# A change to a kernel

A Trainium2 kernel in raw Bass. Each change is traced through the code before it is run; then its result is given, and at the end why.

## The inputs

The reference program's inputs, by name, type and shape:

~~~text
L0_attn_x: float32 [2, 2048, 128]
L0_attn_W_in: float32 [642, 128]
L0_attn_conv_w: float32 [384, 1, 4]
L0_attn_conv_b: float32 [384]
L0_attn_A_log: float32 [2]
L0_attn_dt_bias: float32 [2]
L0_attn_D_skip: float32 [2]
L0_attn_W_out: float32 [128, 256]
L0_ffn_w_gate: float32 [128, 8]
L0_ffn_w_noise: float32 [128, 8]
L0_ffn_Wd: float32 [8, 128, 64]
L0_ffn_bd: float32 [8, 64]
L0_ffn_Wu: float32 [8, 64, 128]
L0_ffn_bu: float32 [8, 128]
L1_attn_W_q: float32 [128, 128]
L1_ffn_router_w: float32 [8, 128]
L1_ffn_w1: float32 [8, 512, 128]
L1_ffn_b1: float32 [8, 512]
L1_ffn_w2: float32 [8, 128, 512]
L1_ffn_b2: float32 [8, 128]
~~~

## The kernel

This version passes the check below. Parts that the changes do not touch are left out, as marked.

~~~python
from contextlib import ExitStack
import concourse.bass as bass
from concourse import mybir
F32 = mybir.dt.float32
F32R = mybir.dt.float32r
I32 = mybir.dt.int32
U32 = mybir.dt.uint32
ALU = mybir.AluOpType
ACT = mybir.ActivationFunctionType
AX = mybir.AxisListType
P = 128
TILE = 512
CH = TILE // P
NT = 8
NB = 2
NCHUNK = NT * CH
H = 2
N = 64
TAPS = 4
HIST = TAPS - 1
NE = 8
# ... lines 22 to 25 left out
T = NT // NB * TILE
TC = T // P
BLK = 512
NCAP = T // BLK
NBK = 2 * T // BLK + NE - 1
# ... lines 31 to 39 left out
class Steps:
    def __init__(self, sem, per):
        self.sem, self.per = sem, per
    def begin(self, t, k=0):
        self.base, self.k = t * self.per, k
    def inc(self, ins):
        ins.then_inc(self.sem, 1)
        self.k += 1
    def wait(self, eng, back=0):
        eng.wait_ge(self.sem, self.base + self.k - back)
    def then(self, eng, op, *args, **named):
        if self.k:
            self.wait(eng)
        self.inc(op(*args, **named))
    def end(self):
        assert self.k == self.per, (self.sem, self.k, self.per)
# ... lines 56 to 61 left out
def advance(part, n):
    for _ in range(n):
        next(part, None)
# ... lines 65 to 101 left out
    ((MOE, 11, 3), (SSD, 5, 1)),
    ((SSD, 6, 1),),
    (),
# ... lines 105 to 112 stand in the diff
        if i == 0:
            after_first()
def in_round(table, i, b, stages):
# ... lines 116 to 124 left out
def build_kernel(nc, x, xT, W_inT, conv_w, conv_b, A_log, dt_bias, D_skip, W_outT, w_gate, WdT, bd,
                 Wu, bu, Wq, router_wT, w1T, w2T, bias, const, sel, pad, out, wd, cs_d, xs_d, ys_d, yc_d, dc_d):
    ctx = ExitStack()
    with ctx:
        def sb(name, shape, dt=F32):
            return ctx.enter_context(nc.sbuf_tensor(name, shape, dt))
        def bank(name):
            return ctx.enter_context(nc.psum_tensor(name, [P, 512], F32))
        def sem(name):
            return ctx.enter_context(nc.semaphore(name))
# ... lines 135 to 175 left out
        BC = [sb(f"BC{b}", [P, TILE]) for b in range(NB)]
# ... lines 177 to 182 left out
        E = sb("E", [P, H, CH, P])
# ... lines 184 to 199 left out
        x2T = xT_sb
# ... lines 201 to 208 left out
        half = sb("half", [P, CH])
        route = [sb(f"ra{n}", s) for n, s in
                 (("lg", [P, CH, NE]), ("m1", [P, CH]), ("m2", [P, CH]), ("key", [P, CH, NE]),
                  ("kmax", [P, CH]), ("oh1", [P, CH, NE]), ("oh2", [P, CH, NE]),
                  ("d", [P, CH]), ("e2", [P, CH]), ("g", [P, CH, NE]), ("sum", [P, CH]))]
        g16 = sb("g16", [P, CH, 2, 2 * NE], F32R)
        gT = sb("gT", [4 * NE, TILE], F32R)
# ... lines 216 to 222 stand in the diff
        lg, key, gz, oh1, oh2, rank = (sb(f"rb{n}", [P, TC, NE]) for n in ("lg", "key", "gz", "oh1", "oh2", "rank"))
        m1, m2, km, dd, e2, den = (sb(f"rb{n}", [P, TC]) for n in ("m1", "m2", "km", "d", "e2", "den"))
        LEAD = TC // 2
        sumA, sumB, sumC = (sb(f"sum{n}", [P, LEAD + TC, NE]) for n in "ABC")
# ... lines 227 to 232 stand in the diff
        ej = sb("ej", [P, NBK])
        kb = [sb(f"kb{b}", [P, NBK]) for b in range(NB)]
# ... lines 235 to 239 left out
        RH, RU, RY, RD, LAG = 4, 3, 6, 8, 2
        ORDER = tuple(range(NT))
# ... lines 242 to 260 left out
        ps = [bank(f"ps{i}") for i in range(8)]
        ps4 = [p[:, :].rearrange("p (c q) -> p c q", c=CH) for p in ps]
        up_bank, down_bank = (0, 1, 3), (2, 6)
        LATE = NT - 2
# ... lines 265 to 280 left out
        s_tap = Steps(sem("s_tap"), 9)
# ... lines 282 to 292 left out
        s_state = Steps(sem("s_state"), CH * H)
        s_yd, s_yg = sem("s_yd"), sem("s_yg")
        s_ln = {k: (Steps(sem(f"s_{k}"), (2 if k == "ln4" else 1) + CH + (CH - 1)),
# ... lines 296 to 307 left out
        s_ra, s_raexp = Steps(sem("s_ra"), 19), sem("s_rae")
        s_pad, s_wst = sem("s_pad"), sem("s_wst")
        s_rwc = sem("s_rwc")
        s_KIp, s_Gr, s_KI = sem("s_KIp"), sem("s_Gr"), sem("s_KI")
# ... lines 312 to 318 stand in the diff
        s_wup, s_wdown = [sem(f"s_wup{b}") for b in range(2)], [sem(f"s_wdown{b}") for b in range(2)]
        s_did0, s_did, s_gdif, s_gsel = sem("s_did0"), sem("s_did"), sem("s_gdif"), sem("s_gsel")
# ... lines 321 to 325 left out
        s_off, s_cst = Steps(sem("s_off"), 5), sem("s_cst")
# ... lines 327 to 329 left out
        block = ctx.enter_context(nc.Block())
        def kept(n):
# ... lines 332 to 338 stand in the diff
            return pe.matmul(dst, a_lo, b_hi, start=False, stop=stop)
        @block.sync
        def _(sp_):
# ... lines 342 to 356 left out
            def keep(t):
                sp_.wait_ge(s_w, 2 * (t + 1))
                sp_.dma_start(wd[t, :, :], wst[:, :, :].rearrange("p k q -> p (k q)").bitcast(F32)).then_inc(s_wst, 16)
            def tile(t, b):
# ... lines 361 to 369 left out
                if t >= 1:
                    sp_.wait_ge(s_ln["ln1"][0].sem, s_ln["ln1"][0].per * (t - 1) + 1)
# ... lines 372 to 390 left out
            def load_x(n):
                b, j = divmod(n, NBK)
                if j == 0:
                    sp_.wait_ge(s_rb.sem, s_rb.per * b + R_SCHED)
                    sp_.wait_ge(s_scat, 16 * 2 * TC * (b + 1))
# ... lines 396 to 480 left out
        def ln_stats(dve, k, t, src):
            st = s_ln[k][0]
            sets = len(stats[k])
            bn, mv, _ = stats[k][t % sets]
# ... lines 485 to 491 left out
            for c in range(CH):
                st.wait(dve, back=CH - 1)
                ins = nc.vector.bn_aggr(mv[:, c, :], bn[:, c, :])
# ... lines 495 to 500 left out
        def ln_pool(pool, k, t):
            sets = len(stats[k])
            (_, mv, rstd), sh = stats[k][t % sets], shift[k][t % sets]
            L, r, per = nc.gpsimd, s_ln[k][2], 4
# ... lines 505 to 507 left out
            L.tensor_scalar(rstd[:], mv[:, :, 1], EPS, None, ALU.add).then_inc(r, 1)
            L.tensor_scalar(sh[:], mv[:, :, 0], -1.0, None, ALU.mult).then_inc(r, 1)
            pool.wait_ge(r, per * t + 1)
            L.tensor_tensor(rstd[:], rstd[:], half[:], ALU.pow).then_inc(r, 1)
            pool.wait_ge(r, per * t + 3)
            L.tensor_tensor(sh[:], sh[:], rstd[:], ALU.mult).then_inc(r, 1)
        def ln_act(act, k, t, x):
            act.wait_ge(s_ln[k][2], 4 * (t + 1))
            for c in range(CH):
                ins = nc.scalar.activation(x[:, c, :], x[:, c, :], ACT.Identity,
                                           scale=stats[k][t % len(stats[k])][2][:, c:c + 1],
                                           bias=shift[k][t % len(stats[k])][:, c:c + 1])
            ins.then_inc(s_norm[k], 1)
        def twice(v):
            return v.unsqueeze(2).to_broadcast([P, CH, 2, NE])
        def over_e(v, n=CH):
            return v[:, :].unsqueeze(2).to_broadcast([P, n, NE])
        def over_c(v, n=CH):
            return v.unsqueeze(1).to_broadcast([P, n, NE])
        def router_dve(dve, t, logits, emptied):
            st = s_ra
            lg, m1, m2, key, kmax, oh1, oh2, d, e2, g, tot = route
            V = nc.vector
            st.begin(t)
            V.tensor_copy(lg[:], logits).then_inc(emptied, 1)
# ... lines 533 to 558 left out
            st.then(dve, V.tensor_tensor, oh2[:], oh2[:], over_e(e2), ALU.mult)
            yield
            st.then(dve, V.tensor_tensor, g[:], oh1[:], oh2[:], ALU.add)
            yield
            st.then(dve, V.tensor_tensor, g[:], g[:], over_e(tot), ALU.mult)
# ... lines 564 to 566 left out
            st.then(dve, V.tensor_tensor, g16[:, :, :, NE:2 * NE], twice(g[:]), g16[:, :, :, 0:NE].bitcast(F32),
                    ALU.subtract)
            yield
            st.end()
# ... lines 571 to 581 stand in the diff
                st.then(dve, V.tensor_tensor, key[:], src[:], over_e(m, TC), ALU.is_equal)
                yield
                st.then(dve, V.tensor_tensor, key[:], key[:], over_c(rev, TC), ALU.mult)
                yield
                st.then(dve, V.tensor_reduce, at, key[:], AX.X, ALU.max)
                yield
                st.then(dve, V.tensor_tensor, oh[:], key[:], at.unsqueeze(2).to_broadcast([P, TC, NE]),
                        ALU.is_equal)
                yield
            yield from first_of(lg, m1, kmax, oh1)
            st.then(dve, V.scalar_tensor_tensor, out=gz[:], in0=oh1[:], scalar=-3.0e38, in1=lg[:],
                    op0=ALU.mult, op1=ALU.add)
            yield
# ... lines 595 to 616 stand in the diff
            yield
# ... lines 618 to 626 stand in the diff
            yield
            st.then(dve, V.tensor_copy, cumA[:, 4:], nb[:])
            yield
# ... lines 630 to 632 left out
            st.then(dve, V.tensor_tensor, base[:], cumB[:, 4:], nb[:], ALU.subtract)
            yield
            st.then(dve, V.tensor_scalar, base[:], base[:], float(BLK), -1.0, ALU.mult, ALU.add)
            yield
# ... lines 637 to 648 stand in the diff
            yield
            st.then(dve, V.tensor_reduce, ej[:], le[:], AX.X, ALU.add)
# ... lines 651 to 657 left out
            st.then(dve, V.tensor_tensor, le[:], ej[:, :].unsqueeze(2).to_broadcast([P, NBK, NE]),
                    ecol.unsqueeze(1).to_broadcast([P, NBK, NE]), ALU.is_equal)
# ... lines 660 to 666 left out
        def sorter_act(act, b):
            act.wait_ge(s_rb.sem, s_rb.per * b + R_EXP2)
            nc.scalar.activation(e2[:], dd[:], ACT.Exp).then_inc(s_rbexp, 1)
            act.wait_ge(s_rb.sem, s_rb.per * b + R_GZ)
            nc.scalar.activation(gz[:], gz[:], ACT.Exp).then_inc(s_rbexp, 1)
        @block.tensor
        def _(pe):
# ... lines 674 to 687 left out
            def ssd(t, b, k):
                if k < H:
# ... lines 690 to 695 left out
                    for c in range(CH):
                        mm = pe.transpose(ps4[3][:, c, :], xs[b][:, h, c * P:(c + 1) * P], ident)
                    mm.then_inc(s_ssd, 1)
                elif k == 2:
                    pe.wait_ge(s_xdt, 2 * t + 2)
                    for c in range(CH):
                        mm = pe.transpose(ps4[3][:, c, 0:N], BC[b][0:N, c * P:(c + 1) * P],
                                          ident[0:N, 0:N])
                    mm.then_inc(s_ssd, 1)
# ... lines 705 to 707 left out
                    if t >= 1:
                        pe.wait_ge(s_ln["ln1"][0].sem, s_ln["ln1"][0].per * (t - 1) + LN_RES)
                    for c in range(CH):
                        q = slice(c * P, (c + 1) * P)
                        mm = pe.matmul(ps4[4][:, c, :], BC[b][0:N, q], C0[b][:, q], start=True, stop=True)
                    mm.then_inc(s_ssd, 1)
                elif k < 5:
                    h = k - 3
                    pe.wait_ge(s_Bw, 2 * t + h + 1)
                    if h == 0:
                        if t == 0:
                            pe.wait_ge(s_p0["act"], 4)
                        if t >= 1:
                            pe.wait_ge(s_state.sem, s_state.per * t)
# ... lines 722 to 725 left out
                    for c in range(CH):
                        mm = pe.matmul(ps4[2][0:N, c, :], Bw[:, h, c, :], xdt[:, h, c, :],
                                       start=True, stop=True)
                    mm.then_inc(s_ssd, 1)
                elif k < 7:
# ... lines 731 to 744 left out
                    for c in range(CH):
                        mm = pe.matmul(ps4[5][:, c, :], state[b][:, h, c, :], Cs[:, h, c * P:(c + 1) * P],
                                       start=False, stop=c == CH - 1, skip_group_check=True)
                    mm.then_inc(s_ssd, 1)
                elif k == 7:
# ... lines 750 to 753 left out
                    for c in range(CH):
                        for h in range(H):
                            mm = pe.matmul(ps4[4][:, c, :], yg[b][:, h, c * P:(c + 1) * P],
# ... lines 757 to 759 left out
            def moe(t, b, k):
                if k == 1:
# ... lines 762 to 764 left out
                    for c in range(CH):
                        mm = pe.transpose(A4[:, c, :], x1[b][:, c, :], ident)
                    mm.then_inc(s_moe, 1)
                elif k == 2:
# ... lines 769 to 771 left out
                    for c in range(CH):
                        mm = pe.matmul(B[:, c * NE:(c + 1) * NE], x1T[:, c * P:(c + 1) * P], wgate_sb[:],
                                       start=True, stop=True)
                    mm.then_inc(s_moe, 1)
# ... lines 776 to 787 left out
                elif k == 6:
                    pe.wait_ge(s_ra.sem, s_ra.per * (t + 1))
                    pe.wait_ge(s_moeA, 6 * t + A_H2)
                    for c in range(CH):
                        mm = pe.transpose(A4[0:4 * NE, c, :], g16[:, c, :, :].rearrange("p k e -> p (k e)").bitcast(F32), ident)
                    mm.then_inc(s_moe, 1)
# ... lines 794 to 801 left out
                elif k in (9, 10):
# ... lines 803 to 806 left out
                    for c in (0, 1) if k == 9 else (2, 3):
# ... lines 808 to 810 left out
                        mm = pe.matmul(ps4[5][:, c, :], gT[:, q], bu_r[:], start=False, stop=True)
                    if k == 10:
                        mm.then_inc(s_moeO, 1)
            def tail(t, b, k):
                if k == 1:
                    pe.wait_ge(s_norm["ln2"], t + 1)
                    pe.wait_ge(s_ln["ln1"][0].sem, s_ln["ln1"][0].per * min(t + 2, NT))
                    pe.wait_ge(s_M, 2 * min(t + 3, NT))
                    pe.wait_ge(s_state.sem, s_state.per * min(t + 3, NT))
                    if t < LATE:
                        for c in range(CH):
                            mm = pe.transpose(ps4[4][:, c, :], x2[:, c, :], ident)
                        mm.then_inc(s_tail, 1)
                    for c in range(CH):
                        mm = pe.matmul(ps[2 if t < LATE else 5][:, 0:P], x2[:, c, :], x2[:, c, :], start=c == 0,
                                       stop=c == CH - 1)
                    mm.then_inc(s_tail, 1)
                    if t >= LATE:
                        pe.wait_ge(s_G, t + 1)
                        for c in range(CH):
                            mm = pe.transpose(ps4[5][:, c, :], x2[:, c, :], ident)
                        mm.then_inc(s_tail, 1)
            def attention(b, bank, part):
                if part == 0:
# ... lines 835 to 841 left out
                    pe.matmul(bank[:, 0:P], Wq_sb[:], G[b][:], start=True, stop=True)
                    pe.matmul(bank[:, P:P + NE], G[b][:], rwc[:], start=True, stop=True).then_inc(s_KIp, 1)
                else:
# ... lines 845 to 865 stand in the diff
                          start=False, stop=True)
                pe.matmul(bank[:, TC * NE:(TC + 1) * NE], ones, sumC[:, LEAD + TC - 1, :], start=True, stop=True
                          ).then_inc(s_rank, 1)
            def turn_x(n):
                pe.wait_ge(s_xg[n % 2], 16 * (n // 2 + 1))
                if n == 0:
                    pe.wait_ge(s_x2T, LATE)
                    pe.wait_ge(s_ln["ln1"][0].sem, s_ln["ln1"][0].per * NT)
# ... lines 874 to 876 left out
                for c in range(CH):
                    mm = pe.transpose(ps4[4][:, c, :], xg[n % 2][:, c, 0:P], ident)
                mm.then_inc(s_xt, 1)
            def turn_y(n):
# ... lines 881 to 885 left out
                for c in range(CH):
                    mm = pe.transpose(ps4[5][:, c, :], yT[n % 2][:, c * P:(c + 1) * P], ident)
                mm.then_inc(s_yt, 1)
            def up(q):
# ... lines 890 to 894 left out
                if q == 0:
                    pe.wait_ge(s_rb.sem, s_rb.per)
# ... lines 897 to 902 left out
            def down(q):
                n, f = divmod(q, FT)
                pe.wait_ge(s_hhi, q + 1)
                if f == 0:
                    pe.wait_ge(s_wdown[n % 2], 16 * (n // 2 + 1))
                    if n == 0:
                        pe.wait_ge(s_G, LATE)
                        pe.wait_ge(s_state.sem, s_state.per * NT)
# ... lines 911 to 919 left out
            def experts():
# ... lines 921 to 925 left out
                for q in range(last):
                    n, f = divmod(q, FT)
# ... lines 928 to 930 left out
                        turn_x(n + 2)
                    if q == QA:
# ... lines 933 to 953 stand in the diff
                    for f, *a in calls:
                        f(*a)
                    ahead(i, g)
            def time_steps():
                pe.wait_ge(s_in0, 16 * 6)
                for n in range(NCHUNK):
                    mm = pe.matmul(ps[7][:, n * H:(n + 1) * H], xT_sb[:, n // CH, (n % CH) * P:(n % CH + 1) * P],
                                   Win_sb[:, 640:642], start=True, stop=True)
                mm.then_inc(s_p0["pe"], 1)
# ... lines 963 to 967 left out
                pe.matmul(ps[5][:, 0:H * NCHUNK], ones, flat, start=True, stop=True).then_inc(s_p0["pe"], 1)
# ... lines 969 to 976 left out
        def _(act):
            S = nc.scalar
            def split(t, b, k):
# ... lines 980 to 986 left out
                if k == 0:
                    if t >= 1:
                        act.wait_ge(s_tap.sem, s_tap.per * t)
# ... lines 990 to 992 left out
            def front(t, b, k):
                if k < 3:
# ... lines 995 to 997 left out
                    S.activation(acc[:, k, :], ps[(b + k) % 2][:, :], ACT.Identity,
                                 scale=convw_sb[:, k, HIST:TAPS], bias=convb_sb[:, k:k + 1])
                    S.activation(raw[:, k, HIST:], ps[(b + k) % 2][:, :], ACT.Copy).then_inc(s_raw, 1)
# ... lines 1001 to 1011 left out
                if 2 <= k < 5:
                    i = k - 2
                    act.wait_ge(s_tap.sem, s_tap.per * t + (TAPS - 1) * (i + 1))
# ... lines 1015 to 1020 left out
                if k >= 5:
# ... lines 1022 to 1025 left out
                    S.activation(wst[:, 2 * (k - 5), :], wraw[:, k - 5, :], ACT.Copy).then_inc(s_whi, 1)
            def ssd(t, b, k):
                if k < H:
# ... lines 1029 to 1033 left out
                    for c in range(CH):
                        ins = S.activation(E[:, k, c, :], rows[b][:, c, k, :], ACT.Relu, scale=-1.0,
                                           bias=cur[b][:, c, k, K_CS:K_CS + 1])
                    ins.then_inc(s_cs, 1)
                    S.activation(Cs[:, k, :].rearrange("p (c q) -> p c q", c=CH), rows[b][0:N, :, k, :], ACT.Exp)
                    act.wait_ge(s_cs, 2 * t + k + 1)
                    S.activation(E[:, k, :, :], E[:, k, :, :], ACT.Exp, scale=-1.0).then_inc(s_exp, 1)
            A, B = ps[6], ps[7]
            def moe(t, b, k):
                if k == 0:
                    ln_act(act, "ln1", t, x1[b])
                elif k == 1:
# ... lines 1046 to 1049 left out
                    S.activation(x1T[:], A[:, :], ACT.Copy).then_inc(s_moeA, 1)
                    S.activation(x1T_hi[:], A[:, :], ACT.Copy).then_inc(s_x1hi, 1)
# ... lines 1052 to 1060 left out
                elif k == 6:
                    act.wait_ge(s_moe, 11 * t + E_GT)
                    S.activation(gT[:], A[0:4 * NE, :], ACT.Copy).then_inc(s_moeA, 1)
            def tail(t, b, k):
                if k == 0:
                    ln_act(act, "ln2", t, x2)
                else:
                    act.wait_ge(s_tail, 2 * t + (1 if t < LATE else 2))
                    S.activation(x2T[:, t, :], ps[4 if t < LATE else 5][:, :], ACT.Copy).then_inc(s_x2T, 1)
# ... lines 1070 to 1082 stand in the diff
                    ins = S.activation(x3[b][:, 2 * i + k, 0:P], xp[:, g % 4, k, 0:P], ACT.Identity,
                                       scale=rstd3[:, at], bias=shift3[:, at])
                ins.then_inc(s_ln3n, 1)
            def split_x(n):
# ... lines 1087 to 1091 left out
                S.activation(xe_hi[n % 2], ps[4][:, :], ACT.Copy).then_inc(s_xehi, 1)
# ... lines 1093 to 1099 left out
            def experts():
                split_x(0)
                split_x(1)
                for q in range(NB * NBK * FT):
                    n, f = divmod(q, FT)
                    b, j = divmod(n, NBK)
                    bank = ps[up_bank[q % RU]]
                    if f == 0 and j == 0:
                        act.wait_ge(s_rb.sem, s_rb.per * (b + 1))
# ... lines 1109 to 1112 left out
                    S.activation(h1[q % RH], bank[:, :], ACT.Relu, bias=bsel[b][:, j, f:f + 1]
# ... lines 1114 to 1116 left out
                    S.activation(h1_hi[q % RH], bank[:, :], ACT.Relu, bias=bsel[b][:, j, f:f + 1]
                                 ).then_inc(s_hhi, 1)
                    if f == 0 and n >= 1:
                        out_y(n - 1)
                    if f == 2 and n + 2 < NB * NBK:
# ... lines 1122 to 1128 stand in the diff
                        ln_act(act, "ln4", r, o_sb[r % 4])
                out_y(NB * NBK - 1)
# ... lines 1131 to 1137 stand in the diff
                if (i, g) == (NT, 6):
                    sorter_act(act, 0)
            def round_(i, b):
# ... lines 1141 to 1144 left out
            def time_steps():
                act.wait_ge(s_in0, 16 * 6)
                S.activation(expA[:], small_sb[:, 0, :], ACT.Exp).then_inc(s_p0["act"], 1)
                act.wait_ge(s_absv, 1)
                S.activation(sp[1][:], sp[1][:], ACT.Exp, scale=-1.0).then_inc(s_p0["act"], 1)
# ... lines 1150 to 1152 left out
                S.activation(cols[:, :, :, K_CS], ps6v, ACT.Copy).then_inc(s_p0["act"], 1)
                S.activation(cols[:, :, :, K_TOT], ps5v, ACT.Copy).then_inc(s_p0["act"], 1)
                act.wait_ge(s_p0["pe"], 3)
                S.activation(csT[:], ps[4][0:H * NCHUNK, P:2 * P], ACT.Copy).then_inc(s_csT, 1)
                act.wait_ge(s_p0["dve"], 2)
                S.activation(cols[:, :, :, K_REST], cols[:, :, :, K_REST], ACT.Exp).then_inc(s_p0["act"], 1)
                S.activation(cols[:, :, :, K_TOT], cols[:, :, :, K_TOT], ACT.Exp).then_inc(s_p0["act"], 1)
# ... lines 1160 to 1167 left out
        def _(dve):
# ... lines 1169 to 1220 left out
            def ssd(t, b, k):
# ... lines 1222 to 1273 left out
                elif k == 8:
# ... lines 1275 to 1278 left out
                    if t >= 2:
                        dve.wait_ge(s_moe, 11 * (t - 2) + E_XT)
                        dve.wait_ge(s_ln["ln2"][0].sem, s_ln["ln2"][0].per * (t - 2) + LN_RES)
# ... lines 1282 to 1326 left out
            def attention(b, bank):
                dve.wait_ge(s_KIp, 2 * b + 1)
                V.tensor_tensor(KR[b][:, 0:P], bank[:, 0:P], ident, ALU.add)
                V.tensor_copy(Gr[:], bank[:, P:P + NE]).then_inc(s_Gr, 1)
                yield
            def attention2(b, bank):
                dve.wait_ge(s_KIp, 2 * b + 2)
                V.tensor_tensor(KR[b][:, P:P + NE], bank[:, P + NE:P + 2 * NE], rwc[:], ALU.add
                                ).then_inc(s_KI, 1)
                yield
            def stats3(g):
                s_ln3.begin(g)
                dve.wait_ge(s_pev, g + 1)
                for k in range(2):
                    s_ln3.inc(V.bn_stats(bn3[:, 2 * g + k, :], xp[:, g % 4, k, 0:P]))
                    yield
                for k in range(2):
                    s_ln3.wait(dve, back=1)
                    ins = V.bn_aggr(mv3[:, 2 * g + k, :], bn3[:, 2 * g + k, :])
                    if k == 0:
                        s_ln3.inc(ins)
                    else:
# ... lines 1349 to 1370 stand in the diff
            def dest(n):
                b, j = divmod(n, NBK)
                dve.wait_ge(s_xg[n % 2], 16 * (n // 2 + 1))
                dve.wait_ge(s_rb.sem, s_rb.per * (b + 1))
# ... lines 1375 to 1409 left out
            def finish(u):
                b, i = divmod(u, NT // NB)
# ... lines 1412 to 1417 left out
                st.inc(V.tensor_tensor(o, y[:, 0, :, :], x3[b][:, CH * i:CH * (i + 1), 0:P], ALU.add))
                yield
                st.wait(dve)
                st.inc(V.tensor_tensor(o, o, y[:, 1, :, :], ALU.add))
# ... lines 1422 to 1428 stand in the diff
                    weave(dest(n))
                for q in range(NB * NBK * FT):
                    n, f = divmod(q, FT)
                    i = q % RH
                    dve.wait_ge(s_hhi, q + 1)
                    V.tensor_tensor(h1_lo[i], h1[i], h1_hi[i].bitcast(F32), ALU.subtract
# ... lines 1435 to 1440 left out
                    if q == QA:
                        weave(attention(1, ps[7]))
                    if q == QA + 1:
# ... lines 1444 to 1450 stand in the diff
                    if n in SUM_AT:
                        if f == 0:
# ... lines 1453 to 1459 stand in the diff
                if (i, g) == (NT, 0):
                    yield from attention2(0, ps[0])
# ... lines 1462 to 1471 stand in the diff
                for g, calls in enumerate(in_round(DVE_ROUND, i, b, (None, front, ssd, moe, tail))):
                    urgent = [({front: FRONT, ssd: SSD, moe: MOE, tail: TAIL}[f], a[-1]) in URGENT
# ... lines 1474 to 1476 left out
            def time_steps():
# ... lines 1478 to 1481 left out
                do(V.tensor_tensor(bu_lo[:], bu_sb[:], bu_hi[:].bitcast(F32), ALU.subtract))
# ... lines 1483 to 1485 left out
                V.memset(half[:], -0.5).then_inc(s_prep, 1)
# ... lines 1487 to 1525 left out
        def _(pool):
            L = nc.gpsimd
# ... lines 1528 to 1533 left out
            def decays(t, b):
# ... lines 1535 to 1537 left out
                if t >= 2:
                    pool.wait_ge(s_exp, 2 * (t - 1))
                    pool.wait_ge(s_state.sem, s_state.per * (t - 1))
                L.tensor_copy(cur[b][:], cols[:, CH * t:CH * (t + 1), :, :]).then_inc(s_cur, 1)
            def parts(src, hi, lo, hisem, losem, n):
                L.tensor_copy(hi, src).then_inc(hisem, 1)
                pool.wait_ge(hisem, n)
                L.tensor_tensor(lo, src, hi.bitcast(F32), ALU.subtract).then_inc(losem, 1)
            def front(t, b, k):
# ... lines 1547 to 1549 left out
                elif k >= 5:
                    pool.wait_ge(s_whi, 2 * t + k - 4)
                    L.tensor_tensor(wst[:, 2 * (k - 5) + 1, :], wraw[:, k - 5, :],
                                    wst[:, 2 * (k - 5), :].bitcast(F32), ALU.subtract).then_inc(s_w, 1)
            def ssd(t, b, k):
                if k < H:
# ... lines 1556 to 1561 left out
                    L.tensor_tensor(Cs[:, h, :], C0[b][:], Cs[:, h, :], ALU.mult).then_inc(s_Cs, 1)
# ... lines 1563 to 1570 left out
            def moe(t, b, k):
                if k == 1:
# ... lines 1573 to 1575 left out
                    L.tensor_tensor(x1T_lo[:], x1T[:], x1T_hi[:].bitcast(F32), ALU.subtract
                                    ).then_inc(s_x1lo, 1)
                elif k == 11:
                    ln_pool(pool, "ln2", t)
            def between():
# ... lines 1581 to 1605 stand in the diff
                    pool.wait_ge(s_ln3n, TC // 2 * (b + 1))
                    pool.wait_ge(s_rb.sem, s_rb.per * b + R_POS)
                for i in range(lo, hi):
                    c, k = divmod(i, 2)
                    L.indirect_dma_start(xs_d[b][:, :], bass.IndirectOffsetOnAxis(ap=pos[b][:, k, c:c + 1], axis=0),
                                         x3[b][:, c, :], None).then_inc(s_scat, 16)
            def put_c(m):
                pool.wait_ge(s_yc[m % 4], 32 * (m // 4 + 1))
                for c in range(CH):
                    L.indirect_dma_start(ys_d[1][:, :], bass.IndirectOffsetOnAxis(ap=dc[m % 4][:, c:c + 1], axis=0),
                                         yc[m % 4][:, c, :], None).then_inc(s_ysc[m % 4], 16)
            def get_y(lo, hi):
# ... lines 1618 to 1620 left out
                for i in range(lo, hi):
                    u, at = divmod(i, 2 * CH)
                    k, c = divmod(at, CH)
                    at = CH * u + c
                    L.indirect_dma_start(yl[u][:, k, c, :], None, ys_d[0],
# ... lines 1626 to 1633 stand in the diff
                get_y(3 * 2 * CH, 4 * 2 * CH)
                for u in range(1, NT // NB):
                    ln_pool(pool, "ln4", u)
                for m in range(UNITS):
                    put_c(m)
                for u in range(NT // NB, NT):
# ... lines 1640 to 1648 stand in the diff
                for g, calls in enumerate(in_round(POOL_ROUND, i, b, (split, front, ssd, moe, None))):
                    for f, *a in calls:
# ... lines 1651 to 1727 left out
~~~

## The check

Each version is built for the chip and then run in the instruction-level simulator with its race detector on. The run must end, and the outputs must be finite and agree with the reference within bounds. A version can fail by a data race, a semaphore race, a deadlock, NaN or inf, wrong values, a read of memory that it has not written, or a refusal by the build. The simulator fills memory that was never written with NaN and refuses most reads of bytes that still belong to an earlier tile.

## Change 1, to the kernel above

~~~diff
--- before.py
+++ after.py
@@ -105,8 +105,8 @@
 )
 URGENT = ((MOE, 11), (SSD, 0), (SSD, 1), (SSD, 2), (SSD, 3), (SSD, 4), (SSD, 5), (SSD, 6), (TAIL, 1))
 QA = 0
-PREP = tuple(QA + 2 + (3 * i + 1) // 2 for i in range(NCHUNK // 4))
-QS = PREP[-1] + 5
+PREP = tuple(QA + i for i in (3, 4, 5, 9, 10, 11, 12, 13))
+QS = QA
 def rounds(do, after_first):
     for i in range(NT + 3):
         do(i, i % 2)
@@ -216,7 +216,7 @@
         Gr = sb("Gr", [P, NE])
         rwc = sb("rwc", [P, NE])
         KR = [sb(f"KR{b}", [P, P + NE]) for b in range(NB)]
-        xp = sb("xp", [P, 4, 2, P + NE])
+        xp = sb("xp", [P, 4, 2, P])
         bn3, mv3 = sb("bn3", [P, NB * TC, 6]), sb("mv3", [P, NB * TC, 2])
         rstd3, shift3 = sb("rstd3", [P, NB * TC]), sb("shift3", [P, NB * TC])
         x3 = [sb(f"x3{b}", [P, TC, ROW]) for b in range(NB)]
@@ -227,6 +227,7 @@
         pos = [sb(f"pos{b}", [P, 2, TC], U32) for b in range(NB)]
         posf = sb("posf", [P, 2, TC])
         full = sb("full", [P, NE, NCAP])
+        count = sb("count", [P, NE])
         nb, base = sb("nb", [P, NE]), sb("base", [P, NE])
         cumA, cumB = sb("cumA", [P, 4 + NE]), sb("cumB", [P, 4 + NE])
         le = sb("le", [P, NBK, NE])
@@ -312,7 +313,7 @@
         s_pre, s_pev = sem("s_pre"), sem("s_pev")
         s_ln3, s_ln3v, s_ln3r, s_ln3n = Steps(sem("s_ln3"), 3), sem("s_ln3v"), sem("s_ln3r"), sem("s_ln3n")
         s_lg = sem("s_lg")
-        s_rb, s_rbexp = Steps(sem("s_rb"), 45), sem("s_rbe")
+        s_rb, s_rbexp = Steps(sem("s_rb"), 49), sem("s_rbe")
         s_rank = sem("s_rank")
         s_scat = sem("s_scat")
         s_xg = [sem(f"s_xg{b}") for b in range(2)]
@@ -332,7 +333,7 @@
             if n < NBK:
                 return s_yst[n % RY], 16 * (n // RY + 1)
             return s_cst, 32 * (n - NBK + 1)
-        R_EXP2, R_GZ, R_SUM, R_POS, R_SCHED = 12, 13, 23, 37, 42
+        R_SUM, R_RANK, R_EXP2, R_GZ, R_POS, R_SCHED = 17, 29, 35, 36, 41, 46
         def mm3(pe, dst, a_hi, a_lo, b_hi, b_lo, start=True, stop=True):
             pe.matmul(dst, a_hi, b_hi, start=start, stop=False)
             pe.matmul(dst, a_hi, b_lo, start=False, stop=False)
@@ -571,11 +572,13 @@
         def router_act(act, t):
             act.wait_ge(s_ra.sem, s_ra.per * t + 12)
             nc.scalar.activation(route[8][:], route[7][:], ACT.Exp).then_inc(s_raexp, 1)
-        def sorter_dve(dve, b, psr):
+        def sorter_dve(dve, b, psl, psr):
             st, V = s_rb, nc.vector
             st.begin(b)
-            dve.wait_ge(s_lg, TC // 2 * (b + 1))
-            st.inc(V.tensor_reduce(m1[:], lg[:], AX.X, ALU.max))
+            dve.wait_ge(s_lg, b + 1)
+            st.inc(V.tensor_copy(lg[:], psl[:, 0:TC * NE].rearrange("p (c e) -> p c e", c=TC)))
+            yield
+            st.then(dve, V.tensor_reduce, m1[:], lg[:], AX.X, ALU.max)
             yield
             kmax = x3[b][:, :, P]
             def first_of(src, m, at, oh):
@@ -595,22 +598,6 @@
             st.then(dve, V.tensor_reduce, m2[:], gz[:], AX.X, ALU.max)
             yield
             yield from first_of(gz, m2, km[:, :], oh2)
-            st.then(dve, V.tensor_tensor, dd[:], m2[:], m1[:], ALU.subtract)
-            yield
-            st.then(dve, V.tensor_tensor, gz[:], lg[:], over_e(m1, TC), ALU.subtract)
-            yield
-            dve.wait_ge(s_rbexp, 2 * (b + 1))
-            st.then(dve, V.tensor_reduce, den[:], gz[:], AX.X, ALU.add)
-            yield
-            st.then(dve, V.scalar_tensor_tensor, out=den[:], in0=den[:], scalar=1e-9, in1=e2[:],
-                    op0=ALU.mult, op1=ALU.add)
-            yield
-            st.then(dve, V.tensor_scalar, den[:], den[:], 1.0, None, ALU.add)
-            yield
-            st.then(dve, V.reciprocal, x3[b][:, :, P + 2], den[:])
-            yield
-            st.then(dve, V.tensor_tensor, x3[b][:, :, P + 3], e2[:], x3[b][:, :, P + 2], ALU.mult)
-            yield
             def shifted(v, n):
                 return v[:, LEAD - n:LEAD + TC - n, :]
             st.then(dve, V.tensor_tensor, shifted(sumA, 0), oh1[:], oh2[:], ALU.add)
@@ -618,9 +605,14 @@
             for src, dst, n in ((sumA, sumB, 1), (sumB, sumC, 2), (sumC, sumB, 4), (sumB, sumC, 8)):
                 st.then(dve, V.tensor_tensor, shifted(dst, 0), shifted(src, 0), shifted(src, n), ALU.add)
                 yield
+            st.then(dve, V.tensor_tensor, dd[:], m2[:], m1[:], ALU.subtract)
+            yield
+            st.then(dve, V.tensor_tensor, gz[:], lg[:], over_e(m1, TC), ALU.subtract)
+            yield
             dve.wait_ge(s_rank, b + 1)
-            count = psr[:, TC * NE:(TC + 1) * NE]
-            st.then(dve, V.tensor_tensor, full[:], count.unsqueeze(2).to_broadcast([P, NE, NCAP]),
+            st.then(dve, V.tensor_copy, count[:], psr[:, TC * NE:(TC + 1) * NE])
+            yield
+            st.then(dve, V.tensor_tensor, full[:], count[:, :].unsqueeze(2).to_broadcast([P, NE, NCAP]),
                     steps.unsqueeze(1).to_broadcast([P, NE, NCAP]), ALU.is_gt)
             yield
             st.then(dve, V.tensor_reduce, nb[:], full[:], AX.X, ALU.add)
@@ -637,12 +629,30 @@
             st.then(dve, V.tensor_tensor, rank[:], psr[:, 0:TC * NE].rearrange("p (c e) -> p c e", c=TC),
                     over_c(base[:, :], TC), ALU.add)
             yield
-            for k, oh, tmp in ((0, oh1, key), (1, oh2, gz)):
-                st.then(dve, V.tensor_tensor, tmp[:], oh[:], rank[:], ALU.mult)
-                yield
-                st.then(dve, V.tensor_reduce, posf[:, k, :], tmp[:], AX.X, ALU.add)
+            for k, oh in ((0, oh1), (1, oh2)):
+                st.then(dve, V.tensor_tensor, key[:], oh[:], rank[:], ALU.mult)
+                yield
+                st.then(dve, V.tensor_reduce, posf[:, k, :], key[:], AX.X, ALU.add)
                 yield
             st.then(dve, V.tensor_copy, pos[b][:], posf[:])
+            yield
+            scale = rstd3[:, TC * b:TC * (b + 1)]
+            dve.wait_ge(s_ln3r, 4 * TC // 4 * (b + 1))
+            st.then(dve, V.tensor_tensor, dd[:], dd[:], scale, ALU.mult)
+            yield
+            st.then(dve, V.tensor_tensor, gz[:], gz[:], scale.unsqueeze(2).to_broadcast([P, TC, NE]), ALU.mult)
+            yield
+            dve.wait_ge(s_rbexp, 2 * (b + 1))
+            st.then(dve, V.tensor_reduce, den[:], gz[:], AX.X, ALU.add)
+            yield
+            st.then(dve, V.scalar_tensor_tensor, out=den[:], in0=den[:], scalar=1e-9, in1=e2[:],
+                    op0=ALU.mult, op1=ALU.add)
+            yield
+            st.then(dve, V.tensor_scalar, den[:], den[:], 1.0, None, ALU.add)
+            yield
+            st.then(dve, V.reciprocal, x3[b][:, :, P + 2], den[:])
+            yield
+            st.then(dve, V.tensor_tensor, x3[b][:, :, P + 3], e2[:], x3[b][:, :, P + 2], ALU.mult)
             yield
             st.then(dve, V.tensor_tensor, le[:], jcol.unsqueeze(2).to_broadcast([P, NBK, NE]),
                     cumB[:, 4:].unsqueeze(1).to_broadcast([P, NBK, NE]), ALU.is_ge)
@@ -845,21 +855,32 @@
                     pe.wait_ge(s_Gr, b + 1)
                     pe.matmul(bank[:, P + NE:P + 2 * NE], Wq_sb[:], Gr[:], start=True, stop=True
                               ).then_inc(s_KIp, 1)
+            def logits(b, bank):
+                pe.wait_ge(s_KI, b + 1)
+                for c in range(TC):
+                    u = NT // NB * b + c // CH
+                    mm = pe.matmul(bank[:, c * NE:(c + 1) * NE],
+                                   x2T[:, u, (c % CH) * P:(c % CH + 1) * P], KR[b][:, P:P + NE], start=True, stop=True)
+                mm.then_inc(s_lg, 1)
             def half(g, bank, lag):
                 b, i = divmod(g, TC // 2)
-                if i < lag:
+                if i < 2:
                     pe.wait_ge(s_KI, b + 1)
-                else:
+                if i >= lag:
                     pe.wait_ge(s_pev, g + 1 - lag)
+                if i == (1, 0)[b]:
+                    pe.wait_ge(s_rb.sem, s_rb.per * b + 1)
+                if b == 1 and i == 3:
+                    pe.wait_ge(s_rb.sem, s_rb.per + R_RANK)
                 for k in range(2):
                     c = 2 * i + k
                     u = NT // NB * b + c // CH
-                    mm = pe.matmul(bank[:, k * (P + NE):(k + 1) * (P + NE)],
-                                   x2T[:, u, (c % CH) * P:(c % CH + 1) * P], KR[b][:], start=True, stop=True)
+                    mm = pe.matmul(bank[:, k * P:(k + 1) * P],
+                                   x2T[:, u, (c % CH) * P:(c % CH + 1) * P], KR[b][:, 0:P], start=True, stop=True)
                 mm.then_inc(s_pre, 1)
             def ranks(b, bank):
                 pe.wait_ge(s_rb.sem, s_rb.per * b + R_SUM)
-                pe.wait_ge(s_pev, TC // 2 * (b + 1))
+                pe.wait_ge(s_pev, TC // 2 * (b + 1) if b == 0 else TC // 2 + 3)
                 rows = bank[:, 0:TC * NE]
                 pe.matmul(rows, tri, sumA[:, LEAD:, :].rearrange("p c e -> p (c e)"), start=True, stop=False)
                 pe.matmul(rows, ones, sumC[:, LEAD - 1:LEAD + TC - 1, :].rearrange("p c e -> p (c e)"),
@@ -933,21 +954,25 @@
                         attention(1, ps[7], 0)
                     if q == QA + 1:
                         attention(1, ps[7], 1)
+                    if q == QA + 2:
+                        logits(1, ps[7])
                     if q in PREP:
                         half(TC // 2 + PREP.index(q), ps[7], 1)
                     down(q)
                     if f == 2 and n > 0:
                         turn_y(n - 1)
-                    if q == QS + 5:
+                    if q == QS + 6:
                         ranks(1, ps[7])
                 turn_y(NB * NBK - 1)
             def ahead(i, g):
                 if (i, g) in ((NT - 1, 6), (NT - 1, 7)):
                     attention(0, ps[0], g - 6)
+                if (i, g) == (NT, 0):
+                    logits(0, ps[0])
                 if i == NT and g < 4:
                     for k in (0, 1):
-                        half(2 * g + k, ps[k], 2)
-                if (i, g) == (NT, 7):
+                        half(2 * g + k, ps[1 - k], 2)
+                if (i, g) == (NT, 4):
                     ranks(0, ps[0])
             def round_(i, b):
                 for g, calls in enumerate(in_round(PE_ROUND, i, b, (None, front, ssd, moe, tail))):
@@ -1070,13 +1095,12 @@
             def keep(g, bank):
                 act.wait_ge(s_pre, g + 1)
                 if g >= 4:
-                    act.wait_ge(s_lg, g - 3)
                     act.wait_ge(s_ln3n, g - 3)
-                S.activation(xp[:, g % 4, :, :], bank[:, 0:2 * (P + NE)].rearrange("p (k q) -> p k q", k=2),
+                S.activation(xp[:, g % 4, :, :], bank[:, 0:2 * P].rearrange("p (k q) -> p k q", k=2),
                              ACT.Copy).then_inc(s_pev, 1)
             def norm(g):
                 b, i = divmod(g, TC // 2)
-                act.wait_ge(s_ln3r, 4 * (g + 1))
+                act.wait_ge(s_ln3r, 4 * (g // 2 + 1))
                 act.wait_ge(s_pev, g + 1)
                 for k in range(2):
                     at = slice(2 * g + k, 2 * g + k + 1)
@@ -1122,7 +1146,7 @@
                         split_x(n + 2)
                     if q in PREP:
                         keep(TC // 2 + PREP.index(q), ps[7])
-                    if q == QS + 2:
+                    if q == QS + 17:
                         sorter_act(act, 1)
                     if n - 2 in SUM_AT and f == 2:
                         r = TURN[SUM_AT[n - 2]]
@@ -1131,7 +1155,7 @@
             def ahead(i, g):
                 if i == NT and g < 4:
                     for k in (0, 1):
-                        keep(2 * g + k, ps[k])
+                        keep(2 * g + k, ps[1 - k])
                 if i == NT and 1 <= g < 5:
                     for k in (0, 1):
                         norm(2 * (g - 1) + k)
@@ -1349,22 +1373,13 @@
                         ins.then_inc(s_ln3v, 1)
                     yield
                 s_ln3.end()
-            def logits3(g):
-                i = g % (TC // 2)
-                dve.wait_ge(s_ln3r, 4 * (g + 1))
-                dve.wait_ge(s_pev, g + 1)
-                V.tensor_tensor(lg[:, 2 * i:2 * i + 2, :], xp[:, g % 4, :, P:P + NE],
-                                rstd3[:, 2 * g:2 * g + 2].unsqueeze(2).to_broadcast([P, 2, NE]), ALU.mult
-                                ).then_inc(s_lg, 1)
-                yield
             def places():
-                count = ps[7][:, TC * NE:(TC + 1) * NE]
                 s_off.begin(0)
                 s_off.inc(V.scalar_tensor_tensor(out=le[:], in0=jcol.unsqueeze(2).to_broadcast([P, NBK, NE]), scalar=float(BLK),
                                                  in1=base[:, :].unsqueeze(1).to_broadcast([P, NBK, NE]), op0=ALU.mult,
                                                  op1=ALU.subtract))
                 s_off.then(dve, V.tensor_scalar, le[:], le[:], -1.0, 0.0, ALU.add, ALU.max)
-                s_off.then(dve, V.tensor_tensor, le[:], le[:], count.unsqueeze(1).to_broadcast([P, NBK, NE]), ALU.min)
+                s_off.then(dve, V.tensor_tensor, le[:], le[:], count[:, :].unsqueeze(1).to_broadcast([P, NBK, NE]), ALU.min)
                 s_off.then(dve, V.tensor_reduce, ej[:], le[:], AX.X, ALU.add)
                 s_off.then(dve, V.tensor_copy, place[:], ej[:])
                 s_off.end()
@@ -1422,7 +1437,7 @@
                 yield
                 yield from ln_stats(dve, "ln4", r, o)
             def experts():
-                sort = sorter_dve(dve, 1, ps[7])
+                sort = sorter_dve(dve, 1, ps[7], ps[7])
                 done = None
                 for n in range(2):
                     low_x(n)
@@ -1444,7 +1459,7 @@
                         weave(attention2(1, ps[7]))
                     if q - 1 in PREP:
                         weave(stats3(TC // 2 + PREP.index(q - 1)))
-                    advance(sort, {0: 7, 1: 6, 3: 4, 4: 6, 6: 4, 7: 4, 8: 4, 9: 4, 10: 4, 11: 4}.get(q - QS, 0))
+                    advance(sort, {3: 6, 4: 6, 5: 5, 7: 12, 8: 5, 16: 2, 17: 5, 18: 4, 19: 4}.get(q - QS, 0))
                     if q == FT * NBK // 2:
                         dve.wait_ge(s_rb.sem, 2 * s_rb.per)
                         places()
@@ -1453,7 +1468,7 @@
                             done = finish(SUM_AT[n])
                         advance(done, (0, 2, 4, 4)[f])
                 take_y(NB * NBK - 1)
-            sort0 = sorter_dve(dve, 0, ps[0])
+            sort0 = sorter_dve(dve, 0, ps[0], ps[0])
             def ahead(i, g):
                 if (i, g) == (NT - 1, 7):
                     yield from attention(0, ps[0])
@@ -1462,10 +1477,7 @@
                 if i == NT and 1 <= g < 5:
                     for k in (0, 1):
                         yield from stats3(2 * (g - 1) + k)
-                if i == NT and 2 <= g < 6:
-                    for k in (0, 1):
-                        yield from logits3(2 * (g - 2) + k)
-                for _ in range({(NT, 6): 13, (NT, 7): 10, (NT + 1, 0): 14, (NT + 1, 1): 9, (NT + 1, 2): 2}.get((i, g), 0)):
+                for _ in range({(NT, 0): 1, (NT, 1): 4, (NT, 2): 6, (NT, 3): 6, (NT, 5): 12, (NT, 6): 7, (NT, 7): 5, (NT + 1, 2): 5, (NT + 1, 3): 3}.get((i, g), 0)):
                     next(sort0, None)
                     yield
             def round_(i, b):
@@ -1581,25 +1593,22 @@
                 pool.wait_ge(s_in, 16 * 10)
                 parts(Wd_sb, Wd_hi[:], Wd_lo[:], s_wd0, s_wd, 1)
                 decays(0, 0)
-            def norm3(g):
-                b, i = divmod(g, TC // 2)
-                at = slice(2 * g, 2 * g + 2)
-                pool.wait_ge(s_ln3v, g + 1)
+            def norm3(v):
+                at, b = slice(4 * v, 4 * v + 4), 4 * v // TC
+                pool.wait_ge(s_ln3v, 2 * (v + 1))
                 L.tensor_scalar(rstd3[:, at], mv3[:, at, 1], EPS, None, ALU.add).then_inc(s_ln3r, 1)
                 L.tensor_scalar(shift3[:, at], mv3[:, at, 0], -1.0, None, ALU.mult).then_inc(s_ln3r, 1)
-                pool.wait_ge(s_ln3r, 4 * g + 1)
-                L.tensor_tensor(rstd3[:, at], rstd3[:, at], half[:, 0:2], ALU.pow).then_inc(s_ln3r, 1)
-                pool.wait_ge(s_ln3r, 4 * g + 3)
+                pool.wait_ge(s_ln3r, 4 * v + 1)
+                L.tensor_tensor(rstd3[:, at], rstd3[:, at], half[:, 0:4], ALU.pow).then_inc(s_ln3r, 1)
+                pool.wait_ge(s_ln3r, 4 * v + 3)
                 L.tensor_tensor(shift3[:, at], shift3[:, at], rstd3[:, at], ALU.mult).then_inc(s_ln3r, 1)
                 if b == 1:
-                    pool.wait_ge(s_ln3r, 4 * (g + 1))
-                    L.tensor_tensor(lg[:, 2 * i:2 * i + 2, :], xp[:, g % 4, :, P:P + NE],
-                                    rstd3[:, at].unsqueeze(2).to_broadcast([P, 2, NE]), ALU.mult).then_inc(s_lg, 1)
-                    for k in range(2):
-                        c = slice(2 * g + k, 2 * g + k + 1)
-                        ins = L.tensor_scalar(x3[b][:, 2 * i + k, 0:P], xp[:, g % 4, k, 0:P], rstd3[:, c], shift3[:, c],
-                                              ALU.mult, ALU.add)
-                    ins.then_inc(s_ln3n, 1)
+                    pool.wait_ge(s_ln3r, 4 * (v + 1))
+                    for c in range(4 * v, 4 * v + 4):
+                        ins = L.tensor_scalar(x3[b][:, c - TC, 0:P], xp[:, c // 2 % 4, c % 2, :], rstd3[:, c:c + 1],
+                                              shift3[:, c:c + 1], ALU.mult, ALU.add)
+                        if c % 2:
+                            ins.then_inc(s_ln3n, 1)
             def scatter(b, lo, hi):
                 if lo == 0:
                     pool.wait_ge(s_pad, 16 * 4 * (b + 1))
@@ -1626,8 +1635,8 @@
                                          bass.IndirectOffsetOnAxis(ap=pos[0][:, k, at:at + 1], axis=0)
                                          ).then_inc(s_yget[u], 16)
             def experts():
-                for g in range(TC // 2):
-                    norm3(TC // 2 + g)
+                for v in range(TC // 4):
+                    norm3(TC // 4 + v)
                 scatter(1, 0, 2 * TC)
                 get_y(0, 3 * 2 * CH)
                 ln_pool(pool, "ln4", 0)
@@ -1640,9 +1649,8 @@
                     ln_pool(pool, "ln4", TURN[u])
             def ahead(i, g):
                 if i == NT and 1 <= g < 5:
-                    for k in (0, 1):
-                        norm3(2 * (g - 1) + k)
-                at = {(NT, 7): (0, 5), (NT + 1, 1): (5, 11), (NT + 1, 3): (11, 15), (NT + 1, 6): (15, 32)}.get((i, g))
+                    norm3(g - 1)
+                at = {(NT, 7): (0, 8), (NT + 1, 1): (8, 13), (NT + 1, 3): (13, 17), (NT + 1, 6): (17, 32)}.get((i, g))
                 if at:
                     scatter(0, *at)
             def round_(i, b):
~~~

### Trace

1. Hunks in order.
   - `PREP` becomes q = 3,4,5,9..13 and `QS` = 0.
   - `xp` loses NE columns; `count` [P,8] is added.
   - `s_rb` per goes 45→49, with new R_ constants.
   - `sorter_dve` copies logits out of PSUM, is reordered, and scales by `rstd3` late.
   - PE gains `logits`, new waits in `half`, a new `s_pev` count in `ranks`, and swapped banks ps[0]/ps[1].
   - ACT `keep`/`norm` waits change, and `sorter_act(1)` moves to q=17.
   - DVE drops `logits3`; `places` reads `count`; the advance tables change.
   - Pool `norm3` takes four columns per call; the scatter splits change.

2. Do the new constants match the step order? Copy 1, m1 2, `first_of` 3-6, gz 7, m2 8, `first_of` 9-12, sumA 13, four adds 14-17: R_SUM=17. Then dd 18, gz 19, count 20, full 21, nb 22, cumA 23. Old R_POS=37 forces three steps into lines 630-632, so 24-26; base 27, 28; rank 29=R_RANK. Key/posf 30-33, pos 34, dd scaled 35=R_EXP2, gz scaled 36=R_GZ, den 37-39, reciprocal 40, second gate 41=R_POS. The tail was 42-37=5 and then 3, giving 46 and 49. All match.

3. Are enough steps issued? sort0: 1+4+6+6+12+7+5+5+3=49. Batch 1: 6+6+5+12+5+2+5+4+4=49. The old totals were 48 and 47 for 45 steps. Extra yields that are not `s_rb` steps could only sit in lines 651-657 or 660-666, which are left out; the printed lines show one next per step. Skipping `st.end()` would lose only an assertion.

4. Are logits ordered in bank ps[0]? `logits(0)` waits `s_KI`≥1, which `attention2` increments after reading the bank. DVE waits `s_lg`≥1 and copies (s_rb=1). `half(0)` goes to ps[1]; `half(1)` goes to ps[0] and has i=1, so it waits `s_rb`≥1. `half(2)`/ps[1] waits `s_pev`≥1 and `half(3)`/ps[0] waits ≥2. ACT uses `ps[1 - k]` too, so the pairs agree. Closed.

5. DVE at (NT,0) now waits for PE at the same (NT,0). PE's `logits` needs only `attention2`, issued just before on DVE. Could a PE call in that group need a DVE call woven after the copy? The tables and the weave order at 1474-1476 are left out; no printed line forms that cycle.

6. `logits` reads all four tiles at once, earlier than the halves did. Is x2T tile 3 complete? With NT+3 rounds the tail is at i-3, so tile 4's PE tail runs in round 7. It waits `s_norm["ln2"]`≥5, raised by ACT after the tile 3 x2T copy on a strict FIFO queue. For batch 1, `down(1)` waited `s_hhi`≥2 before q=2, and ACT issues those relus after the tile 7 copy. Both hold.

7. `ranks(0)` at (NT,4) waits s_rb≥17 (reached at DVE (NT,3)) and s_pev≥8, so all keeps have left ps[0]. DVE steps 20 and 29 read it at (NT,5). The next writer is `up(0)`, which waits `s_rb.per`=49. Clean.

8. xp slots, batch 0: `keep(4)` no longer waits `s_lg`. Its old reader `logits3` is gone. It waits s_ln3n≥1 from `norm(0)`, which waited s_ln3r≥4, which followed s_ln3v≥2, so stats of g=0 and 1 are finished. `norm(2)` waits 8, produced by `norm3(1)` after stats3(2) and (3) at (NT,2); `keep(3)` was at (NT,1). `norm(7)` waits 16, the total of v=0..3. No cycle appears.

9. Pool operands: `half[:, 0:4]` fits [P,4]. v=4 gives b=16//16=1, columns 16..19, x3 columns 0..3 and xp slots 0,0,1,1. v=7 ends at column 31, slot 3. Its waits 4v+1 and 4v+3 cover the first tensor_scalar and the pow. The same-partition work stays on the same cores and has semaphore waits.

10. Batch 1, bank ps[7]. q=2: `logits(1)` waits s_KI≥2 from DVE q=1. q=3: `half(8)` waits s_rb≥50, the copy at DVE q=3. That needs relu(3), which precedes ACT's `keep(8)` in program order; relu(3) needs up(3). The lead of `up` is left out, though LAG=2 points to up running ahead. `half(9)` waits pev≥9, `half(10)` ≥10.

11. q=6: `ranks(1)` waits s_rb≥66 (DVE reaches step 17 at q=5) and s_pev≥11, meaning `keep(10)` at q=5. Is ps[7] overwritten before the rank read? `half(11)` at q=9 has i=3 and waits s_rb≥49+29=78. DVE issues steps 18-29 at q=7. `count` is in SBUF by step 20, so `places` at q=30 does not read a bank full of halves. Closed.

12. Slots of batch 1: `keep(12)` at q=10 waits s_ln3n≥9 from `norm3(4)`, which needs s_ln3v≥10, from stats3(9) at DVE q=5. `keep(14)` waits ≥11 from `norm3(5)`, needing stats3(11) at q=10; `keep(14)` is at q=12. `keep(15)` needs 12, from the same call. The last, `norm3(7)`, needs stats3(15) at q=14. Step 35 at q=16 waits s_ln3r≥32, which is the total for v=0..7.

13. Exponentials: `sorter_act(1)` sits at ACT q=17, after relu(17); DVE gave steps 35 and 36 at q=16 and waits s_rbexp≥4 at q=17. Batch 0: ACT at (NT,6) meets DVE step 36 there, and den follows at (NT,7). `gz` and `dd` must survive steps 20-34: the loop now uses only `key`, so they do.

14. Values: the per-token scale is positive, so both maxima and one-hots stay the same on unscaled logits. (m2-m1)·rstd and (lg-m1)·rstd equal the old arguments. Scatter waits R_POS=41, which covers both gates, and s_ln3n 8 or 16. Splits 0-8, 8-13, 13-17, 17-32 are contiguous.

15. Space falls by 256-32=224 bytes per partition. The VectorE copies from PSUM have one PSUM input. The ACT view `0:2*P` as k=2 matches `xp`. The `s_lg` increments now come from PE alone.

16. No fault follows from the printed lines. The riskiest access is `half(11)` overwriting ranks in ps[7], closed by the wait on `R_RANK`; the next is `half(1)` over the logits, closed by `s_rb`≥1. Residual doubt lies in the unseen weave order at (NT,0) and the sorter's hidden yields, either of which would show as a deadlock. The forecast is a pass.

Verdict before the run: it passes the check (chance of passing: 77 in 100).

### Result

The version passed the check. It also gave the right result on a Trainium2 chip.

## Why change 1 passed

A near version deadlocked:

~~~text
DeadlockException: Deadlock detected!
simulate(): machine quiescent with 54 timeline(s) still parked — deadlock:
  core 0 I-170: parked on SemWait { wait: SyncWait { sync_type: semaphore, id: 145, ant_name: Some("s_ln1"), wait_mode: sem_ge_imm, wait_value: Some(49), wait_reg: None }, receive_overhead_ns: 0 }
  core 0 I-2485: parked on SemWait { wait: SyncWait { sync_type: semaphore, id: 181, ant_name: Some("s_rb"), wait_mode: sem_ge_imm, wait_value: Some(1), wait_reg: None }, receive_overhead_ns: 29 }
[cut]
~~~

From that version to this one:

~~~diff
--- before.py
+++ after.py
@@ -1478,5 +1478,5 @@
                     for k in (0, 1):
                         yield from stats3(2 * (g - 1) + k)
-                for _ in range({(NT, 1): 5, (NT, 2): 6, (NT, 3): 6, (NT, 5): 12, (NT, 6): 7, (NT, 7): 5, (NT + 1, 2): 5, (NT + 1, 3): 3}.get((i, g), 0)):
+                for _ in range({(NT, 0): 1, (NT, 1): 4, (NT, 2): 6, (NT, 3): 6, (NT, 5): 12, (NT, 6): 7, (NT, 7): 5, (NT + 1, 2): 5, (NT + 1, 3): 3}.get((i, g), 0)):
                     next(sort0, None)
                     yield
~~~

The fragile place is the new gate in `half`: with `if i == (1, 0)[b]`, `half(1)` in group (NT, 0) waits `s_rb` ≥ 1, because it overwrites the logits in `ps[0]`. DVE must therefore issue the sorter's first step, the copy into `lg`, before anything on its queue that depends on `half(1)`.

The passing table has `(NT, 0): 1`. The copy follows `attention2(0, ps[0])` and needs only `s_lg` ≥ 1, which PE raises in `logits(0, ps[0])` ahead of both halves.

The near version put the copy in `(NT, 1): 5`. In that group `ahead` first yields `stats3(0)` and `stats3(1)`, and the sorter loop comes after them. `stats3(1)` waits `s_pev` ≥ 2, raised by `keep(1)`. That waits `s_pre` ≥ 2, raised by `half(1)`, which waits `s_rb` ≥ 1, raised by the copy behind `stats3(1)`: a cycle.

The message shows a wait on `s_rb` with value 1. It names no engine, so I-2485 is likely `half(1)`. The `s_ln1` wait for 49 = 8·6 + 1 is likely the sync queue's wait for tile 7, held up behind the stall.

The deciding rule comes from the code: a wait holds its queue, so the increment it needs must not stand behind a wait that depends on it. The message confirms the stall.

The trace in hindsight. The forecast was right. Steps 4 and 5 came nearest: they order the logits in `ps[0]` and ask whether the copy at (NT, 0) can close a loop. Neither step, nor step 8's "No cycle appears", follows `stats3(1)` to `keep(1)` to `half(1)` to the copy, so the reason for the group of the first sorter step was missed. Step 16 named `half(11)` as the riskiest access instead.



Step 5 left the weave order at (NT, 0) open, step 3 the sorter's left-out yields, and step 10 rested on a guess about the lead of `up`. The simulator pass settles all three as far as deadlock goes; the separate chip run gave the right result.

To carry over. When a bank's next writer newly waits for a reader's step, check that this step is issued on its own queue before any wait that depends on that writer. Include waits earlier in the same group, such as `stats3(1)` ahead of the sorter loop.
